# A change to a kernel

A Trainium2 kernel in raw Bass. Each change is traced through the code before it is run; then its result is given, and at the end why.

## The inputs

From the reference program:

~~~python
kernel_name = 'mk_adaln_ffn_d2_seqx_r4_9e93fd'
~~~

The reference program's inputs, by name, type and shape:

~~~text
x: float32 [32, 64, 1024]
cond_128: float32 [32, 128]
fside_S_0: float32 [64]
L0_cond_W0: float32 [128, 128]
L0_cond_b0: float32 [128]
L0_cond_W1: float32 [128, 128]
L0_cond_b1: float32 [128]
L0_cond_W2: float32 [128, 8]
L0_cond_b2: float32 [8]
L0_cond_weight: float32 [8, 64, 64, 1]
L0_cond_bias_k: float32 [8, 64]
L0_ffn_gate: float32 [8, 16]
L0_ffn_kernel: float32 [1024, 1024]
L0_ffn_bias: float32 [1024]
L0_ffn_lora_A: float32 [16, 32, 1024]
L0_ffn_lora_B: float32 [16, 1024, 32]
L0_ffn_lora_A_shared: float32 [32, 1024]
L0_ffn_lora_B_shared: float32 [1024, 32]
L1_cond_weight: float32 [64, 16, 9]
L1_cond_c_weight: float32 [64, 128]
L1_ffn_w12: float32 [2048, 1024]
L1_ffn_b12: float32 [2048]
L1_ffn_w3: float32 [1024, 1024]
L1_ffn_b3: float32 [1024]
~~~

## The kernel

This version passes the check below. Parts that the changes do not touch are left out, as marked.

~~~python
import numpy as np
import concourse.bass as bass
from concourse import mybir
from contextlib import ExitStack
F32 = mybir.dt.float32
F32R = mybir.dt.float32r
ALU = mybir.AluOpType
ACT = mybir.ActivationFunctionType
AX = mybir.AxisListType
P = 128
NB, NC, NL = 32, 64, 1024
ROWS = NB * NC
TILES = ROWS // P
KT = NL // P
HALF = 512
# ... lines 16 to 18 left out
NLORA, RANK = 16, 32
# ... lines 20 to 22 left out
PH, BLK = 8, NL // 8
CG, GRP, TAPS = 16, 4, 9
PAD = TAPS // 2
RB = ROWS // HALF
NJ = NL // P
def layered_kernel(nc, x, cond, fside, c0_w0, c0_b0, c0_w1, c0_b1, c0_w2, c0_b2, c0_weight, c0_bias_k,
                   f0_gate, f0_kernel, f0_bias, lora_a, lora_b, lora_a_s, lora_b_s,
                   c1_weight, c1_c_weight, w12, b12, w3, b3, out):
# ... lines 31 to 33 left out
    x8_dram = nc.dram_tensor("x8_scratch", [PH, CG, NB * GRP, BLK + 1], F32).ap()
    h_dram = nc.dram_tensor("h_scratch", [NJ, P, ROWS], F32).ap()
    lb_dram = nc.dram_tensor("lora_b_scratch", [NG + 1, 2, RANK, NL], F32).ap()
    r_dram = nc.dram_tensor("r_scratch", [ROWS, NL], F32).ap()
    c_dram = nc.dram_tensor("c_scratch", [2, P, 8, 256], F32).ap()
    a_dram = nc.dram_tensor("a_scratch", [NJ - 2, P, 2 * NL], F32).ap()
# ... lines 40 to 42 left out
    with ctx:
        BASE = -(-nc.sbuf_base // 64) * 64
        def at(name, shape, kb, dt=F32):
            return nc.alloc_sbuf_tensor_at(name, shape, dt, offset=BASE + int(kb * 1024))
        def sem(name):
            return ctx.enter_context(nc.semaphore(name))
        wk_hi = at("wk_hi", [P, KT, NL], 0, F32R)
        wk_lo = at("wk_lo", [P, KT, NL], 32, F32R)
# ... lines 51 to 57 left out
        x_in = [at(f"x_in{s}", [P, NL], 128 + 4 * s) for s in range(4)]
# ... lines 59 to 66 left out
        lb_1 = [at(f"lb_1{s}", [P, NL], 158.25 + 4 * s, F32R) for s in range(2)]
        lb_2 = [at(f"lb_2{s}", [P, NL], 182.25 + 4 * s, F32R) for s in range(2)]
        y_bias = at("y_bias", [P, ROWS], 166.25)
        mix = at("mix", [P, TILES, P], 174.25)
        c_bias = at("c_bias", [P, ROWS], 182.25)
        taps = at("taps", [P, GRP, 2, P], 190.25)
        f_bias = at("f_bias", [P, NL], 194.25)
        ident = at("ident", [P, P], 198.25)
        b12_s = at("b12_s", [P, 2, NJ], 198.75)
        gate_e = at("gate_e", [P, NG, R8], 199)
        raw = [at(f"raw{s}", [P, NL], k) for s, k in enumerate((199.75, 203.75, 90, 140))]
        expert = at("expert", [P, OC * NC], 152.25)
        att_s = at("att_s", [P, 4, 4, NB], 153.25)
        la_raw = at("la_raw", [P, OCT, NL], 48)
        lb_t = at("lb_t", [P, OCT, 4, PH, 32], 112)
        mix_t = at("mix_t", [P, 4 * OC, 2, NC], 144.25)
        lb_c = [[at(f"lb_c_{n}{pair}", [P, NL], k) for pair, k in enumerate(ks)]
                for n, ks in (("hi", (162.25, 186.25)), ("lo", (199.75, 203.75)))]
        wpad = at("wpad", [NC, 24, CG], 136)
        w9_raw = at("w9_raw", [NC, CG, TAPS], 137.5)
        cw_raw = at("cw_raw", [NC, ND], 138.25)
        lbs_t = at("lbs_t", [RANK, NL], 158.25)
        lbs_c = [at("lbs_hi", [RANK, NL], 170.25), at("lbs_lo", [RANK, NL], 158.25)]
        sel = at("sel", [NLORA, P], 190.25)
        yb_r, ones = at("yb_r", [P, HALF // 2], 155.25), at("ones", [P, P], 157.25)
        las_raw = at("las_raw", [RANK, NL], 186.25)
        small = iter(range(int(182.25 * 32), int(186.25 * 32)))
        def tiny(name, shape):
            k = next(small)
            for _ in range(-(-4 * int(np.prod(shape[1:])) // 32) - 1):
                next(small)
            return at(name, shape, k / 32)
        w0_s, w1_s = at("w0_s", [P, P], 138.75), at("w1_s", [P, P], 139.25)
        emb_s, emb_t = tiny("emb_s", [NB, ND]), tiny("emb_t", [ND, NB])
# ... lines 101 to 110 left out
        SLOT_KB = [8 * n for n in range(16)] + [199.75]
        cf = [at(f"cf{n}", [P, 8, 256], k) for n, k in enumerate(SLOT_KB)]
        cr = [at(f"cr{n}", [P, 8, 256], k, F32R) for n, k in enumerate(SLOT_KB)]
        x8 = [at(f"x8_{s}", [P, 2 * GRP, BLK + 1], 128 + 4.03125 * s) for s in range(6)]
        c_st = [at(f"c_st{s}", [P, 256], 194.25 + s) for s in range(4)]
        Af = [at(f"w_a_f{s}", [P, 2, PH, P], k) for s, k in enumerate((128, 152.25))]
        Alo = [at(f"w_a_lo{s}", [P, 2, PH, P], k, F32R) for s, k in enumerate((128, 152.25))]
        Sf = [at(f"w_s_f{s}", [P, 4, 4, P], k) for s, k in enumerate((136, 160.25))]
        Slo = [at(f"w_s_lo{s}", [P, 4, 4, P], k, F32R) for s, k in enumerate((136, 160.25))]
        Shi = [at(f"w_s_hi{s}", [P, 4, 4, P], k, F32R) for s, k in enumerate((144, 168.25))]
        Ahi = [at(f"w_a_hi{s}", [P, 12, P], k, F32R) for s, k in enumerate((182.25, 176.25))]
        raw2 = at("w_a_raw", [P, 2, PH, P], 24)
        raw_first = [at(f"raw_first{s}", [P, NL], 64 + 4 * s) for s in range(2)]
        s1 = [at(f"s1_{s}", [P, HALF], (190.25, 188.25)[s]) for s in range(2)]
        s2 = [at(f"s2_{s}", [P, HALF], (192.25, 194.25)[s]) for s in range(2)]
        s3 = at("s3", [P, HALF], 196.25)
        r_t = [at(f"r_t{s}", [P, NL], 199.75 + 4 * s) for s in range(2)]
        b3_s = at("b3_s", [P, NL], 90)
        QH = KT // 2
        UNITS = TILES // 2
        def operand(name, f_kb, hi_kb):
            return (at(f"w3_{name}_f", [P, QH, HALF], f_kb), at(f"w3_{name}_hi", [P, QH, HALF], hi_kb, F32R),
                    at(f"w3_{name}_lo", [P, QH, HALF], f_kb, F32R))
        B11, B21 = operand("b11", 0, 112), operand("b21", 16, 72)
        T2, T1 = operand("t2", 128, 8), operand("t1", 144, 40)
        T3, B22 = operand("t3", 48, 199.75), operand("b22", 56, 32)
        T4 = operand("t4", 120, 96)
        W3_OPS = (B11, B21, T2, T1, T3, B22, T4)
        w3_raw = [at(f"w3_raw{s}", [P, NL], 4 * s) for s in range(2)]
        w3_t = [at(f"w3_t{s}", [P, NJ, P], 16 + 4 * s) for s in range(2)]
        w3_d = [at(f"w3_d{s}", [P, QH, P], 2 * s) for s in range(4)]
        h_f = [at(f"h_f{s}", [P, NJ, 2, P], (24, 152.25)[s]) for s in range(2)]
        h_lo = [at(f"h_lo{s}", [P, NJ, 2, P], (24, 152.25)[s], F32R) for s in range(2)]
        hs_f = [at(f"hs_f{s}", [P, 4, QH, P], (136, 160.25)[s]) for s in range(2)]
        hs_lo = [at(f"hs_lo{s}", [P, 4, QH, P], (136, 160.25)[s], F32R) for s in range(2)]
        h_hi0 = [at(f"h_hi0{s}", [P, NJ, P], (182.25, 176.25)[s], F32R) for s in range(2)]
        h_hi1 = [at(f"h_hi1{s}", [P, QH, P], (186.25, 180.25)[s], F32R) for s in range(2)]
        hs_hi = [at(f"hs_hi{s}", [P, 4, QH, P], (104, 168.25)[s], F32R) for s in range(2)]
        res = [at(f"res{s}", [P, 2, NL], 80 + 8 * s) for s in range(2)]
        ps = ctx.enter_context(nc.psum_tensor("ps", [P, 8 * HALF], F32))
        def bank(n, k=1):
            return ps[:, n * HALF:(n + k) * HALF]
# ... lines 153 to 155 left out
        small_in = sem("small_in")
        gate_in, la_in, las_in = sem("gate_in"), sem("la_in"), sem("las_in")
        expert_in, fbias_in, b12_in = sem("expert_in"), sem("fbias_in"), sem("b12_in")
# ... lines 159 to 165 left out
        mix_zeroed, wpad_zeroed = sem("mix_zeroed"), sem("wpad_zeroed")
# ... lines 167 to 179 left out
        wpad_made, taps_mm, taps_made = sem("wpad_made"), sem("taps_mm"), sem("taps_made")
# ... lines 181 to 185 left out
        lora_taken = sem("lora_taken")
# ... lines 187 to 217 left out
        b3_in = sem("b3_in")
        w3_raw_in, w3_turned, w3_sum_made = sem("w3_raw_in"), sem("w3_turned"), sem("w3_sum_made")
        w3_stored = sem("w3_stored")
        w3_in = [sem(f"w3_in{n}") for n in range(7)]
        h_loaded = [sem(f"h_loaded{s}") for s in range(2)]
        r_made, r_stored = sem("r_made"), [sem(f"r_stored{s}") for s in range(2)]
        w3_hi_made, w3_lo_made = sem("w3_hi_made"), sem("w3_lo_made")
        hs_made = sem("hs_made")
        h_hi_made, h_lo_made = sem("h_hi_made"), sem("h_lo_made")
        res_loaded = [sem(f"res_loaded{s}") for s in range(2)]
        o_mm = sem("o_mm")
        out_made = sem("out_made")
        out_stored = [sem(f"out_stored{s}") for s in range(2)]
        OUT_BANK = {"x": 0, "y": 2, "w": 4}
        N_LORA = 8
# ... lines 233 to 239 stand in the diff
            if n in POOL_WK:
                eng.wait_ge(wk_lo_pool, n + 1)
            else:
                eng.wait_ge(raw_free, n + 1 - len(POOL_WK))
        lb_raw = [at(f"lb_raw{s}", [P, NL], 144.25 + 4 * s) for s in range(2)] + [at(f"lb_raw{s}", [P, NL], 74 + 4 * s) for s in (2, 3)]
        LB_FIRST, LB_NEXT = (256, 96), 48
        HALF_UNITS, GATE_UNITS, PREPS = NJ, 2 * NJ, 2 * NJ - 2
        PRODUCTS = ("b11", "b21", "t2", "t1", "t3", "b22", "t4")
        LO_A, HI_A = dict(zip(PRODUCTS, (12, 13, 4, 6, 8, 10, 0))), dict(zip(PRODUCTS, (1, 3, 5, 7, 9, 11, 2)))
        LO_B, HI_B = dict(zip(PRODUCTS, (14, 1, 5, 16, 4, 12, 8))), dict(zip(PRODUCTS, (13, 9, 6, 7, 15, 10, 11)))
        W_BLOCK = list(range(NJ)) + [7, 6, 0, 1, 2, 3, 4, 5]
        def unit_set(u):
            return 1 - u % 2 if u < HALF_UNITS else u % 2
# ... lines 253 to 259 left out
        def lb_result(n):
            return bank(LB_BANKS[n]).rearrange("p (c q b) -> p c q b", c=2, q=PH)
        def lb_part(hl, n):
            m = LB_ORDER[n]
            return (lb_c[hl][m % 2][:, :].rearrange("p (c b q) -> p c q b", c=4, q=PH)
                    [:, 2 * (m // 2):2 * (m // 2) + 2])
        lb_w = lb_dram[0:NG].rearrange("g h (k o r) n -> h o k g r n", k=2, o=2)
        def first_group_lb(eng, pair):
            eng.wait_ge(lbs_stored, 32)
            eng.wait_ge(lb_shared, 64)
            eng.wait_ge(lora_taken, 4 + pair + 3)
# ... lines 271 to 277 left out
        def _(sp):
# ... lines 279 to 286 left out
            with nc.allow_non_contiguous_dma(reason="a gate of 8 x 16"):
                sp.dma_start(gate_t[:, :], f0_gate.rearrange("g n -> n g")).then_inc(gate_in, 16)
            def load_wk(k):
                load_raw(raw_of(k), f0_kernel[k * P:(k + 1) * P, :])
# ... lines 291 to 306 left out
                for a in range(4):
                    sp.dma_start(lb_raw[c][32 * a:32 * a + 32, :].rearrange("b (n e) -> b n e", n=4),
                                 lb_v[c, a]).then_inc(lb_in[c], 16)
            sp.wait_ge(gate_mm, 1)
            load_lora_b(2)
            load_lora_b(3)
            load_raw(RAW_LBS, lora_b_s.rearrange("(b o) r -> b (o r)", b=32), rows=32)
            sp.wait_ge(mix_mm, 4)
            load_lora_b(0)
            load_lora_b(1)
            store_bias(0, yb_c, yb_stored)
            load_wk(4)
            load_wk(5)
            store_bias(1, cb_c, cb_stored)
            load_wk(6)
            load_wk(7)
            wait_slot(sp, raw_of(5))
            sp.dma_start(b3_s[:, :], b3.partition_broadcast(P)).then_inc(b3_in, 16)
            sp.wait_ge(lbs_made, 2)
            for dst, hl in ((lb_1[0][64:96, :], 0), (lb_1[0][96:128, :], 0)):
                sp.dma_start(dst.bitcast(F32), lbs_c[hl][:, :]).then_inc(lb_shared, 16)
            for hl in range(2):
                sp.dma_start(lb_dram[NG, hl], lbs_c[hl][:, :]).then_inc(lbs_stored, 16)
            sp.wait_ge(cb_stored, 16)
            for dst, hl in ((lb_2[0][64:96, :], 0), (lb_2[0][96:128, :], 1)):
                sp.dma_start(dst.bitcast(F32), lbs_c[hl][:, :]).then_inc(lb_shared, 16)
            wait_slot(sp, raw_of(KT - 2))
            load_x(3, 3)
            sp.wait_ge(taps_mm, 1)
            load_x(2, 2)
            sp.wait_ge(yb_stored, 16)
            sp.wait_ge(lbs_stored, 32)
            sp.wait_ge(lb_shared, 64)
            sp.dma_start(y_bias[:, QUART:], bias_dram[0, QUART:].partition_broadcast(P)).then_inc(bias_rest_loaded, 16)
            first_group_lb(sp, 0)
            sp.wait_ge(lora_taken, N_LORA)
            for pair in range(2):
                for hl in range(2):
                    for odd in range(2):
                        sp.dma_start(lb_w[hl, odd, pair], lb_c[hl][pair][64 * odd:64 * odd + 64, :]).then_inc(lb_stored[pair], 16)
            x8_rows = x8_dram.rearrange("k c (t n) e -> n t c k e", n=2 * GRP)
            def store_x1(t, s, made):
                sp.wait_ge(x1_made, made)
                sp.wait_ge(pads_made, 4)
                for n in range(2 * GRP):
                    sp.dma_start(x8_rows[n, ds(t, 1)].rearrange("a c k e -> (a c) k e"),
                                 slots(x1_t[s])[n * CG:(n + 1) * CG, :].rearrange("p (k e) -> p k e", e=BLK + 1)
                                 ).then_inc(x1_stored[s], 16)
                sp.wait_ge(r_made, made - 2)
                sp.dma_start(r_dram[ds(t * P, P), :], r_t[s][:, :]).then_inc(r_stored[s], 16)
            def load_lb(s, src, top):
# ... lines 358 to 389 left out
            w12_v = w12.rearrange("(h m j b) l -> h j b m l", h=2, m=4, j=NJ, b=32)
            w3_v = w3.rearrange("(c m b) l -> c b m l", c=NJ, m=4, b=32)
            def load_w12(n):
                for half in range(2):
                    if n > 1:
                        sp.wait_ge(w_free, 2 * n + half - 1)
                    for q in range(4):
                        dst = (raw if n else raw_first)[half][32 * q:32 * q + 32, :].rearrange("b (m l) -> b m l", m=4)
                        sp.dma_start(dst, w12_v[half, n, :, :, 256 * q:256 * q + 256]).then_inc(w_in[half], 16)
# ... lines 399 to 401 left out
            def load_a(n):
                if n == HALF_UNITS:
                    sp.wait_ge(g_mm, 7 * HALF_UNITS - 5)
                    sp.wait_ge(a_stored, 16 * (NJ - 2))
# ... lines 406 to 408 left out
            def load_x8(t):
# ... lines 410 to 412 left out
                for part in range(2):
                    k0 = (part * 4 + PAD) % PH
                    sp.dma_start(x8[s][part * P // 2:(part + 1) * P // 2, :, :].rearrange("p n e -> p (n e)"),
                                 x8_dram[k0:k0 + 4, :, t * 2 * GRP:(t + 1) * 2 * GRP, :].rearrange("k c n e -> (k c) (n e)")
# ... lines 417 to 419 left out
            store_x1(TILES - 4, 0, TILES - 1)
            store_x1(TILES - 3, 1, TILES)
            def load_c_bias(half):
                rows = slice(half * ROWS // 2, (half + 1) * ROWS // 2)
                sp.dma_start(c_bias[:, rows], bias_dram[1, rows].partition_broadcast(P)).then_inc(c_bias_loaded[half], 16)
            sp.wait_ge(cb_stored, 16)
            load_c_bias(0)
            sp.wait_ge(y_mm, 2 * TILES)
            sp.wait_ge(xb_made, TILES)
# ... lines 429 to 432 left out
            store_x1(TILES - 2, 0, TILES + 1)
            store_x1(TILES - 1, 1, TILES + 2)
            for s in range(2):
                sp.wait_ge(x1_stored[s], 128 * TILES // 2)
# ... lines 437 to 448 left out
            for s in range(2):
                sp.wait_ge(r_stored[s], 16 * TILES // 2)
# ... lines 451 to 473 left out
            def store_w3(k):
# ... lines 475 to 478 left out
                for i, op in enumerate((3, 4, 2, 6)):
# ... lines 480 to 489 left out
            def gate_unit(u):
                if u + 1 < NJ - 2:
# ... lines 492 to 538 left out
            def store_block(u, s, a, half, made):
                sp.wait_ge(out_made, made)
                cols = slice(half * HALF, (half + 1) * HALF)
# ... lines 542 to 545 left out
            def rows_of_out(u, s, last=False):
                store_tile(u, s, 0, u * 7 + 6)
                store_tile(u, s, 1, u * 7 + 7)
                if not last:
# ... lines 550 to 557 left out
            for a, half, n in ((0, 0, 2), (1, 1, 5), (0, 1, 6), (1, 0, 7)):
                store_block(UNITS - 1, 1, a, half, 7 * (UNITS - 1) + n)
# ... lines 560 to 562 left out
        def _(pool):
# ... lines 564 to 573 left out
            for dst, src in ((cw_raw[:, :], c1_c_weight), (w9_raw[:, :, :], c1_weight),
                             (fside_s[:, :], fside.partition_broadcast(NB))):
                pool.dma_start(dst, src).then_inc(small_in, 16)
            pool.memset(ones[:, :], 1.0).then_inc(consts_made, 1)
            pool.memset(wpad[:, :, :], 0.0).then_inc(wpad_zeroed, 1)
# ... lines 579 to 583 left out
            for k in POOL_WK:
# ... lines 585 to 589 left out
            pool.wait_ge(lora_taken, 4)
# ... lines 591 to 603 left out
            pool.wait_ge(wk_lo_made, KT - len(POOL_WK))
# ... lines 605 to 621 left out
            for t in range(TILES - 4, TILES - 2):
# ... lines 623 to 627 left out
        def _(act):
            act.sem_inc(c_taken, 8)
            act.dma_start(w0_s[:, :], c0_w0).then_inc(cond_in, 16)
            with nc.allow_non_contiguous_dma(reason="a few columns of small arrays"):
                act.dma_start(b0_s[:, :], c0_b0.rearrange("(p a) -> p a", a=1)).then_inc(cond_in, 16)
                act.dma_start(b1_s[:, :], c0_b1.rearrange("(p a) -> p a", a=1)).then_inc(mlp_in, 16)
                act.dma_start(b2_s[:, :], c0_b2.partition_broadcast(NB)).then_inc(mlp_in, 16)
# ... lines 635 to 637 left out
            def la_hi_part(n):
                act.wait_ge(lora_mm, n + 1)
                act.activation(la_hi[:, 2 * n:2 * n + 2, 0:NG * RANK],
                               bank(LA_BANKS[n]).rearrange("p (a c) -> p a c", a=2), ACT.Copy).then_inc(la_hi_made, 1)
# ... lines 642 to 649 left out
            def wk_hi_part(k):
                n = raw_of(k)
                act.wait_ge(raw_in[n % 4], 16 * (n // 4 + 1))
                act.activation(wk_hi[:, k, :], raw[n % 4][:, :], ACT.Copy).then_inc(wk_hi_made, 1)
            def split_y(t, s, a):
                act.wait_ge(u_mm, t + 1)
                for h in range(2):
                    act.wait_ge(y_taken, t * 2 + h + 1)
                    act.activation(y_hi[s][:, a, 4 * h:4 * h + 4, :].rearrange("p k r -> p (k r)"),
                                   y_f[h][:, :], ACT.Copy).then_inc(y_hi_made, 1)
            def lb_hi_part(n):
                act.wait_ge(lora_mm, 4 + n + 1)
                act.activation(lb_part(0, n).bitcast(F32R), lb_result(n), ACT.Copy).then_inc(lb_hi_made, 1)
            wk_hi_part(0)
            act.wait_ge(mix_zeroed, 1)
            act.wait_ge(mix_mm, 4)
            act.activation(mix[NC:, :, NC:].rearrange("p t (c o) -> p t c o", c=4), mix_result(1), ACT.Copy).then_inc(mix_made, 1)
            act.wait_ge(yb_mm, 1)
            act.activation(y_bias[:, 0:QUART], bank(3)[:, 0:QUART], ACT.Copy).then_inc(yb_made, 1)
            wk_hi_part(1)
            split_y(0, 0, 0)
            act.wait_ge(las_mm, 1)
            act.activation(la_hi[:, :, NG * RANK:], bank(3)[:, 0:KT * RANK].rearrange("p (k r) -> p k r", r=RANK),
# ... lines 673 to 678 stand in the diff
            act.wait_ge(lbs_turned, 1)
            act.activation(lbs_c[0][:, :].bitcast(F32R), lbs_t[:, :], ACT.Copy).then_inc(lbs_made, 1)
            la_hi_part(2)
            wk_hi_part(4)
            la_hi_part(3)
# ... lines 684 to 705 stand in the diff
                for k in range(2, 6):
                    split_y(i * 4 + k, (k // 2) % 2, k % 2)
            for k in range(2, 4):
                split_y(TILES - 4 + k, 1, k % 2)
            def c_hi_part(f, hi):
                act.activation(cr[hi][:, :, :].rearrange("p b e -> p (b e)"), cf[f][:, :, :].rearrange("p b e -> p (b e)"),
                               ACT.Copy).then_inc(c_hi_made, 1)
            def a_hi(n, half):
                s = prep_set(n)
                if n < HALF_UNITS:
                    act.wait_ge(turned, 2 * n + half + 1)
                    src = Af[s]
                else:
                    act.wait_ge(a_in, 16 * (n - HALF_UNITS + 1))
                    src = raw2
                src, dst = (src[:, 0], Ahi[s][:, 0:8]) if half == 0 else (src[:, 1, 4:], Ahi[s][:, 8:])
                act.activation(dst, src, ACT.Copy).then_inc(w_hi_made, 1)
            def s_hi(n, part):
                s, two = prep_set(n), slice(2 * part, 2 * part + 2)
                act.wait_ge(ws_made, 4 * n + 3 + part)
                act.activation(Shi[s][:, two], Sf[s][:, two], ACT.Copy).then_inc(w_hi_made, 1)
            a_hi(0, 0)
            a_hi(0, 1)
            s_hi(0, 0)
            s_hi(0, 1)
            act.wait_ge(c_taken, 8 + 8)
            c_hi_part(0, HI_A["b11"])
            c_hi_part(2, HI_A["b21"])
            for n, name in ((2, "t1"), (2, "t3"), (3, "t2"), (4, "t4"), (4, "b22")):
                act.wait_ge(c_sum_made, n)
                c_hi_part(LO_A[name], HI_A[name])
            def part_copy(u, n):
                x, y = OUT_BANK["x"] + u % 2, OUT_BANK["y"] + u % 2
                act.wait_ge(g_mm, 7 * u + (1, 3, 4)[n])
                if n < 2 and u >= 2:
                    act.wait_ge((ha_stored, hb_stored)[n][u % 2], 16 * (u // 2))
                if n == 2:
                    act.wait_ge(h_made, 4 + 2 * u - 1)
                    if u == 0:
                        for s in range(4):
                            act.wait_ge(c_stored[s], 16 * 4)
                act.activation((s1[u % 2], s2[u % 2], s3)[n][:, :], bank((x, x, y)[n]), ACT.Copy).then_inc(part_copied, 1)
            def silu(u, n):
                act.wait_ge(part_added, 3 * u + (1, 3)[n])
                dst, j = (s1, s2)[n][u % 2], block_of(u)
                act.activation(dst[:, :], dst[:, :], ACT.Silu, bias=b12_s[:, 0, j:j + 1]).then_inc(silu_made, 1)
# ... lines 752 to 780 left out
            act.wait_ge(b12_in, 16 * 8)
# ... lines 782 to 811 left out
            def w3_hi_part(n, done):
                act.wait_ge(w3_in[n], 16)
                act.wait_ge(g_mm, 7 * (GATE_UNITS - 1) + done)
                act.activation(W3_OPS[n][1][:, :, :], W3_OPS[n][0][:, :, :], ACT.Copy).then_inc(w3_hi_made, 1)
            def h_hi_part(u, s, loaded):
                act.wait_ge(h_loaded[s], loaded)
                act.activation(h_hi0[s][:, :, :], h_f[s][:, :, 0, :], ACT.Copy).then_inc(h_hi_made, 1)
                act.activation(h_hi1[s][:, :, :], h_f[s][:, QH:, 1, :], ACT.Copy).then_inc(h_hi_made, 1)
            def hs_hi_part(u, s):
                act.wait_ge(hs_made, u * 4 + 4)
                for n in range(2):
                    act.activation(hs_hi[s][:, 2 * n:2 * n + 2, :, :], hs_f[s][:, 2 * n:2 * n + 2, :, :], ACT.Copy).then_inc(h_hi_made, 1)
# ... lines 824 to 847 left out
        def _(dve):
# ... lines 849 to 856 left out
            for n, m in enumerate(m_r):
# ... lines 858 to 866 left out
            def la_lo_part(n):
                dve.wait_ge(la_hi_made, n + 1)
                dve.tensor_tensor(la_lo[:, 2 * n:2 * n + 2, 0:NG * RANK], bank(LA_BANKS[n]).rearrange("p (a c) -> p a c", a=2),
                                  la_hi[:, 2 * n:2 * n + 2, 0:NG * RANK], ALU.subtract).then_inc(lora_taken, 1)
            def wk_lo_part(k):
                dve.wait_ge(wk_hi_made, k + 1)
                dve.tensor_tensor(wk_lo[:, k, :], raw[raw_of(k) % 4][:, :], wk_hi[:, k, :], ALU.subtract).then_inc(wk_lo_made, 1)
                dve.wait_ge(wk_lo_made, k + 1 - len(POOL_WK))
                dve.sem_inc(raw_free, 1)
            dve.wait_ge(lg_mm, 1)
            link(dve.tensor_tensor(lg[:, :], bank(0)[0:NB, 128:136], b2_s[:, :], ALU.add))
            dve.reduce_max(nmax[:, :], lg[:, :], AX.X, negate=True).then_inc(nmax_made, 1)
            dve.wait_ge(exp_made, 1)
            link(dve.reciprocal(rsum[:, :], esum[:, :]))
            dve.tensor_scalar(att[:, :, :], ex[:, :].unsqueeze(2).to_broadcast([NB, NE, NPART]), rsum[:, :], None,
                              ALU.mult).then_inc(att_made, 1)
            dve.wait_ge(att_mm, 1)
            dve.tensor_tensor(att_s[:, :, :, :], bank(0)[:, 160:160 + NB].unsqueeze(1).unsqueeze(1).to_broadcast([P, 4, 4, NB]),
                              m_r[2][:, :].rearrange("p (c q) -> p q c", c=4).unsqueeze(3).to_broadcast([P, 4, 4, NB]),
                              ALU.mult).then_inc(att_taken, 1)
            dve.wait_ge(biask_in, 16)
            dve.scalar_tensor_tensor(out=yb_r[:, :].rearrange("p (b o) -> p b o", o=NC),
                                     in0=bank(0)[:, 160:160 + QUART // NC].unsqueeze(2).to_broadcast([P, QUART // NC, NC]),
# ... lines 890 to 895 stand in the diff
                                bank(4 + q)[:, 0:OC * NC].rearrange("p (o i) -> p o i", o=OC).unsqueeze(2)
                                .to_broadcast([P, OC, 2, NC])).then_inc(part_taken, 1)
            dve.wait_ge(mix_zeroed, 1)
            dve.wait_ge(mix_mm, 4)
            dve.tensor_copy(mix[0:NC, :, 0:NC].rearrange("p t (c o) -> p t c o", c=4), mix_result(0)).then_inc(mix_made, 1)
            dve.wait_ge(bias_mm, 1)
            dve.tensor_copy(yb_c[:, :], bank(0)[0:NB, 256:256 + NC]).then_inc(bias_made, 1)
            def add_bias(t, first=False):
                for h in range(2):
                    dve.wait_ge(y_mm, t * 2 + h + 1)
                    if not first:
                        dve.wait_ge(y_lo_made, t * 2 + h - 1)
                    dve.tensor_tensor(y_f[h][:, :].rearrange("p (k r) -> p k r", r=P),
                                      bank(h).rearrange("p (k r) -> p k r", r=P),
                                      y_bias[:, ds(t * P, P)].unsqueeze(1).to_broadcast([P, 4, P]), ALU.add).then_inc(y_taken, 1)
            def y_rest(t, s, a):
                for h in range(2):
                    dve.wait_ge(y_hi_made, t * 2 + h + 1)
                    dve.tensor_tensor(y_lo[s][:, a, 4 * h:4 * h + 4, :].rearrange("p k r -> p (k r)"),
                                      y_f[h][:, :], y_hi[s][:, a, 4 * h:4 * h + 4, :].rearrange("p k r -> p (k r)"),
                                      ALU.subtract).then_inc(y_lo_made, 1)
            def take_y(t, s, a):
                add_bias(t)
                y_rest(t, s, a)
            def take_z(g, s, first=False):
# ... lines 921 to 926 left out
                for top in (0, 2 * RANK):
                    a, b = slice(top, top + RANK), slice(top + RANK, top + 2 * RANK)
                    dve.tensor_tensor(z_2[s][a, :], z[a, :], z_1[s][a, :], ALU.subtract)
                    last = dve.tensor_copy(z_2[s][b, :], z_1[s][a, :])
                last.then_inc(z_taken, 1)
# ... lines 932 to 934 left out
                dve.tensor_tensor(blocks(x1_t[s]), bank(2 + 2 * s, 2).rearrange("p (b h q) -> p h q b", h=2, q=4),
                                  blocks(x1_t[s]), ALU.add).then_inc(x1_made, 1)
            def turn_lora_b(c):
                dve.wait_ge(lb_in[c], 64)
                src = lb_raw[c][:, :].rearrange("p (n q k r) -> p k q n r", n=4, q=PH, k=OCT)
                for k in range(OCT):
                    last = dve.transpose(lb_t[:, k, c], src[:, k])
                last.then_inc(lb_turned, 1)
            def lb_lo_part(n):
                dve.wait_ge(lb_hi_made, n + 1)
                dve.tensor_tensor(lb_part(1, n).bitcast(F32R), lb_result(n), lb_part(0, n), ALU.subtract).then_inc(lora_taken, 1)
            dve.wait_ge(yb_made, 1)
            add_bias(0, True)
# ... lines 948 to 963 stand in the diff
            dve.transpose(lbs_t[:, :].rearrange("p (b o q) -> p o q b", b=32, q=PH),
                          raw[RAW_LBS % 4][0:32, :].rearrange("p (o q r) -> p o q r", r=RANK, q=PH)).then_inc(lbs_turned, 1)
            dve.wait_ge(lbs_turned, 1)
            dve.sem_inc(raw_free, 1)
            la_lo_part(2)
            turn_lora_b(2)
            turn_lora_b(3)
            la_lo_part(3)
            dve.wait_ge(lora_mm, 4)
# ... lines 973 to 983 stand in the diff
            take_y(3, 1, 1)
            take_x1(0, 0)
            take_x1(1, 1)
            take_z(1, 1, True)
            def residual(t, s, free):
                dve.wait_ge(x1_made, t + 3)
                if free is not None:
                    dve.wait_ge(r_stored[s], free)
                dve.tensor_tensor(r_t[s][:, :].rearrange("p (b h q) -> p h q b", h=2, q=4), blocks(x1_t[s]),
                                  b3_s[:, :].rearrange("p (b h q) -> p h q b", h=2, q=4), ALU.add).then_inc(r_made, 1)
            dve.wait_ge(b3_in, 16)
            for pair in range(2):
# ... lines 996 to 999 left out
            def take_group(i, k):
                t, g = i * 4 + 2 * k, i * 2 + k
                take_y(t + 2, 1 - k, 0)
                take_x1(t, 0)
                residual(t, 0, i * 32 + 16 * k)
                take_y(t + 3, 1 - k, 1)
# ... lines 1006 to 1012 left out
            take_y(14, 1, 0)
            take_x1(12, 0)
            residual(12, 0, 96)
            take_y(15, 1, 1)
# ... lines 1017 to 1023 left out
            def turn_w12(n, half):
                dve.wait_ge(w_in[half], 64 * (n + 1))
                dst = Af[prep_set(n)][:, half]
                dve.transpose(dst.rearrange("p q (m b) -> p q m b", m=4),
                              (raw if n else raw_first)[half][:, :].rearrange("p (m a q) -> p q m a", m=4, q=PH)).then_inc(turned, 1)
                dve.wait_ge(turned, 2 * n + half + 1)
# ... lines 1030 to 1046 left out
            def a_lo(n, half):
                s = prep_set(n)
                dve.wait_ge(w_hi_made, 4 * n + 1 + half)
                if n < NJ - 2:
                    dve.wait_ge(a_stored, 16 * (n + 1))
                src = Af[s] if n < HALF_UNITS else raw2
                if half == 0:
# ... lines 1054 to 1063 left out
            def c_lo_part(f, hi, lo, his):
                dve.wait_ge(c_hi_made, his)
                dve.tensor_tensor(cr[lo][:, :, :].rearrange("p b e -> p (b e)"), cf[f][:, :, :].rearrange("p b e -> p (b e)"),
                                  cr[hi][:, :, :].rearrange("p b e -> p (b e)"), ALU.subtract).then_inc(c_lo_made, 1)
            def take_half(b, half, dst):
                src = bank(b % 8).rearrange("p (g q o) -> p q g o", g=GRP, q=PH)[:, 4 * half:4 * half + 4]
                return dve.tensor_tensor(dst.rearrange("p (q g o) -> p q g o", q=4, g=GRP), src,
                                         c_bias[:, b * NC:(b + 1) * NC].rearrange("p (g o) -> p g o", g=GRP)
                                         .unsqueeze(1).to_broadcast([P, 4, GRP, CG]), ALU.add)
# ... lines 1073 to 1083 left out
            dve.wait_ge(xb_made, TILES)
            dve.wait_ge(u_mm, TILES + 4)
# ... lines 1086 to 1143 left out
            def hidden_b(u):
                j = block_of(u)
                dve.wait_ge(silu_made, 2 * u + 2)
                dve.scalar_tensor_tensor(out=s2[u % 2][:, :], in0=s3[:, :], scalar=b12_s[:, 1, j:j + 1], in1=s2[u % 2][:, :],
                                         op0=ALU.add, op1=ALU.mult).then_inc(h_made, 1)
            def hidden_a(u):
# ... lines 1150 to 1152 left out
                dve.scalar_tensor_tensor(out=s1[u % 2][:, :], in0=bank(OUT_BANK["x"] + u % 2), scalar=b12_s[:, 1, j:j + 1],
                                         in1=s1[u % 2][:, :], op0=ALU.add, op1=ALU.mult).then_inc(h_made, 1)
            dve.wait_ge(b12_in, 16 * 8)
# ... lines 1156 to 1194 left out
            def turn_w3(k, s):
                dve.wait_ge(w3_raw_in, 8 * 16 * (k + 1))
                dve.transpose(w3_t[s][:, :, :].rearrange("p q (m b) -> p q m b", m=4),
                              w3_raw[s][:, :].rearrange("p (m q a) -> p q m a", m=4, q=NJ)).then_inc(w3_turned, 1)
            def w3_sums(k, part):
                b11, b21 = w3_t[0][:, 0:QH, :], w3_t[0][:, QH:, :]
                b12, b22 = w3_t[1][:, 0:QH, :], w3_t[1][:, QH:, :]
                t1, t3, t2, t4 = [w3_d[n][:, :, :] for n in range(4)]
                if part == 0:
                    dve.wait_ge(w3_turned, 2 * k + 2)
                    dve.tensor_tensor(t1, b12, b11, ALU.subtract).then_inc(w3_sum_made, 1)
                    dve.tensor_tensor(t3, b22, b12, ALU.subtract).then_inc(w3_sum_made, 1)
# ... lines 1207 to 1255 left out
            ADDS = (("x", 0, 0), ("w", 0, 0), ("x", 0, 1), ("y", 1, 1), ("x", 1, 1), ("y", 0, 1), ("x", 1, 0))
            PARTIAL = {1: 0, 4: 3, 5: 2}
            def add(u, s, n, loaded=None):
                b, a, half = ADDS[n]
# ... lines 1260 to 1264 left out
                cols = res[s][:, a, half * HALF:(half + 1) * HALF]
# ... lines 1266 to 1323 left out
        def _(pe):
# ... lines 1325 to 1327 left out
            def products(o, l_hi, l_lo, r_hi, r_lo, first, last):
                for n, (l, r) in enumerate(((l_hi, r_hi), (l_hi, r_lo), (l_lo, r_hi))):
                    for dst, src in zip(o, r):
                        ins = mm(dst, l, src, first and n == 0, last and n == 2)
                return ins
            def la_result(n):
                dst = bank(LA_BANKS[n])
                for a in range(2):
                    cols = dst[:, a * ROWS_G:(a + 1) * ROWS_G].rearrange("p (g k r) -> p k g r", k=OCT, r=R8)
                    for k in range(OCT):
                        c0 = (2 * n + a) * P
                        last = mm(cols[:, k], la_raw[:, k, c0:c0 + P], gate_e[:, :, :].rearrange("p g r -> p (g r)"),
                                  True, True)
                last.then_inc(lora_mm, 1)
# ... lines 1342 to 1361 left out
            for q in range(4):
                pe.wait_ge(part_taken, q + 1)
                for o in range(OC):
                    last = pe.transpose(bank(4 + q)[:, o * P:(o + 1) * P],
                                        mix_t[:, OC * q + o, :, :].rearrange("p d i -> p (d i)"), ident[:, :])
                last.then_inc(mix_mm, 1)
# ... lines 1368 to 1370 left out
            mm(bank(3)[:, 0:QUART], ones[:, :], yb_r[:, :], True, True).then_inc(yb_mm, 1)
            mm(bank(0)[0:NB, 256:256 + NC], att_s[:, 0, 0, :], biask_s[:, :], True, True).then_inc(bias_mm, 1)
            def small_turns():
                pe.wait_ge(small_in, 48)
                pe.wait_ge(las_in, 16)
                pe.wait_ge(yb_made, 1)
                pe.transpose(bank(2)[:, 0:NC], cw_raw[:, :], ident[0:NC, 0:NC])
                for k in range(KT):
                    last = pe.transpose(bank(3)[:, k * RANK:(k + 1) * RANK], las_raw[:, k * P:(k + 1) * P],
                                        ident[0:RANK, 0:RANK])
                last.then_inc(las_mm, 1)
            def conv_bias():
                pe.wait_ge(setup_chain, 7)
# ... lines 1384 to 1390 stand in the diff
                        last = pe.transpose(bank(6 + half)[:, q * NC:(q + 1) * NC],
                                            wpad[:, k0:k0 + PH, :].rearrange("o k c -> o (k c)"), ident[0:NC, 0:NC])
                last.then_inc(taps_mm, 1)
            def lb_result_mm(n):
                m = LB_ORDER[n]
                pe.wait_ge(lb_turned, 2 * (n // 2) + 2)
                dst = bank(LB_BANKS[n])
                for odd in range(2):
                    src = lb_t[:, 2 * (m % 2) + odd, 2 * (m // 2):2 * (m // 2) + 2].rearrange("p c q b -> p (c q b)")
                    last = mm(dst[64 * odd:64 * odd + 64, :], gate_e[:, :, :].rearrange("p g r -> p (g r)"), src,
                              True, True)
                last.then_inc(lora_mm, 1)
            def y_tile(t, slot, loaded, first=False):
                pe.wait_ge(x_loaded[slot], loaded)
                for h in range(2):
                    if not first:
                        pe.wait_ge(y_taken, t * 2 + h - 1)
                    for k in range(4):
                        c0 = (4 * h + k) * P
                        last = mm(bank(h)[:, k * P:(k + 1) * P], x_in[slot][:, c0:c0 + P],
                                  mix[:, ds(t, 1), :].rearrange("p a r -> p (a r)"), True, True)
                    last.then_inc(y_mm, 1)
            def z_group(g, s, first=False):
# ... lines 1414 to 1418 left out
                for k in range(KT):
                    mm(dst, la_g[s][:, k, :], y_hi[s][:, :, k, :], k == 0, False)
                    last = mm(dst, la_g[s][:, k, :], y_lo[s][:, :, k, :], False, k == KT - 1)
                last.then_inc(z_mm, 1)
# ... lines 1423 to 1436 left out
            def u_lora(dst, t, s, a, g):
                pe.wait_ge(z_taken, g + 1)
                rows = slice(a * P, (a + 1) * P)
                for z, b in ((z_1, lb_1), (z_2, lb_2)):
                    for half in range(2):
                        last = mm(dst[half], z[s][:, rows], b[s][:, half * HALF:(half + 1) * HALF], False, b is lb_2)
                last.then_inc(u_mm, 1)
            def first_u(a, k):
                pe.wait_ge(y_lo_made, 2 * a + 1 + k // 4)
                if k in POOL_WK:
                    pe.wait_ge(wk_lo_pool, k + 1)
                else:
                    pe.wait_ge(wk_lo_made, k + 1 - len(POOL_WK))
                return u_step(k, 0, a)
# ... lines 1451 to 1456 stand in the diff
            la_result(0)
            y_tile(1, 1, 16)
            conv_bias()
            la_result(1)
            pe.wait_ge(las_lo_made, 1)
# ... lines 1462 to 1483 stand in the diff
            y_tile(2, 2, 16)
            y_tile(3, 3, 16)
            pe.wait_ge(lb_loaded[0], LB_FIRST[0])
            u_lora(dst, 0, 0, 0, 0)
            u_lora(dst1, 1, 0, 1, 0)
            pe.wait_ge(lora_taken, N_LORA)
            z_group(1, 1)
            def group(i, k):
                t, g = i * 4 + 2 * k, i * 2 + k
                y_tile(t + 2, (2 * k + 2) % 4, i * 16 + (16 if k == 0 else 32))
                u_lora(u_tile(t, k, 0, i * LB_NEXT + LB_FIRST[k]), t, k, 0, g)
                y_tile(t + 3, (2 * k + 3) % 4, i * 16 + (16 if k == 0 else 32))
                u_lora(u_tile(t + 1, k, 1, None), t + 1, k, 1, g)
# ... lines 1497 to 1513 left out
            def convolve(b):
                t = b // 2
                if b in (2, 4):
                    pe.wait_ge(x1_made, TILES + t)
# ... lines 1518 to 1520 left out
                for g in range(GRP):
                    src, dst = x8[t % 6][:, (b % 2) * GRP + g, :], bank(b % 8)[:, g * P:(g + 1) * P]
                    mm(dst, src[:, 0:BLK], taps[:, g, 0, :], True, False)
                    last = mm(dst, src[:, 1:BLK + 1], taps[:, g, 1, :], False, True)
                last.then_inc(conv_mm, 1)
            pe.wait_ge(y_taken, 2 * TILES)
            for b in range(NB):
                convolve(b)
            def gate_product(o, left, slots, name, first):
                lo, hi = slots[0][name], slots[1][name]
                for q in range(4):
                    (l_hi, l_lo), cols = left(q), slice(q * NC, (q + 1) * NC)
                    r_hi, r_lo = cr[hi][:, :, cols], cr[lo][:, :, cols]
                    for n, (l, r) in enumerate(((l_hi, r_hi), (l_hi, r_lo), (l_lo, r_hi))):
                        last = pe.matmul(o, l, r, start=first and q == 0 and n == 0, stop=q == 3 and n == 2,
                                         skip_group_check=True)
                last.then_inc(g_mm, 1)
# ... lines 1538 to 1583 left out
            def out_product(o, left, right, first):
                for k in range(QH):
                    (l_hi, l_lo), (r_hi, r_lo) = left(k), (right[1][:, k, :], right[2][:, k, :])
                    for n, (l, r) in enumerate(((l_hi, r_hi), (l_hi, r_lo), (l_lo, r_hi))):
                        last = pe.matmul(o, l, r, start=first and k == 0 and n == 0, stop=k == QH - 1 and n == 2,
                                         skip_group_check=True)
                last.then_inc(o_mm, 1)
# ... lines 1591 to 1632 left out
def kernel(**inputs):
# ... lines 1634 to 1636 left out
    arrays, args = {}, []
    for name in _INS:
        a = np.ascontiguousarray(inputs[name])
        arrays[f"in_{name}"] = a
        args.append(nc.dram_tensor(f"in_{name}", a.shape, mybir.dt.from_np(a.dtype), kind="ExternalInput").ap())
    out = nc.dram_tensor("out", (NB, NC, NL), F32, kind="ExternalOutput").ap()
    layered_kernel(nc, *args, out)
    r = run_bass_kernel_spmd(nc, [arrays], core_ids=[0])
    return r.results[0]["out"]
~~~

## The check

Each version is built for the chip and then run in the instruction-level simulator with its race detector on. The run must end, and the outputs must be finite and agree with the reference within bounds. A version can fail by a data race, a semaphore race, a deadlock, NaN or inf, wrong values, a read of memory that it has not written, or a refusal by the build. The simulator fills memory that was never written with NaN and refuses most reads of bytes that still belong to an earlier tile.

## Change 1, to the kernel above

~~~diff
--- before.py
+++ after.py
@@ -233,7 +233,7 @@
         LA_BANKS, LB_BANKS = (4, 5, 6, 7), (0, 1, 6, 7)
         RAW_LBS, QUART = 4, HALF // 2
         LB_ORDER = (2, 3, 0, 1)
-        POOL_WK = (0, 1, 2)
+        POOL_WK = (0,)
         def raw_of(k):
             return k if k < RAW_LBS else k + 1
         def wait_slot(eng, n):
@@ -673,6 +673,11 @@
                            ACT.Copy).then_inc(las_hi_made, 1)
             wk_hi_part(2)
             la_hi_part(0)
+            act.wait_ge(taps_mm, 1)
+            for half in range(2):
+                last = act.activation(taps[:, :, half, :].rearrange("p g (q o) -> p g q o", q=PH),
+                                      bank(6 + half).rearrange("p (q g o) -> p g q o", q=PH, g=GRP), ACT.Copy)
+            last.then_inc(taps_made, 1)
             split_y(1, 0, 1)
             wk_hi_part(3)
             la_hi_part(1)
@@ -684,22 +689,18 @@
             wk_hi_part(5)
             with nc.allow_non_contiguous_dma(reason="a few columns of small arrays"):
                 act.dma_start(f_bias[:, :], f0_bias.partition_broadcast(P)).then_inc(fbias_in, 16)
-                for m in range(4):
-                    for h in range(2):
-                        act.dma_start(b12_s[32 * m:32 * m + 32, h, :],
-                                      b12.rearrange("(h m j b) -> h m b j", h=2, m=4, j=NJ)[h, m]).then_inc(b12_in, 16)
             wk_hi_part(6)
             wk_hi_part(7)
-            act.wait_ge(taps_mm, 1)
-            for half in range(2):
-                last = act.activation(taps[:, :, half, :].rearrange("p g (q o) -> p g q o", q=PH),
-                                      bank(6 + half).rearrange("p (q g o) -> p g q o", q=PH, g=GRP), ACT.Copy)
-            last.then_inc(taps_made, 1)
             for n in range(4):
                 lb_hi_part(n)
             first_group_lb(act, 1)
             split_y(2, 1, 0)
             split_y(3, 1, 1)
+            with nc.allow_non_contiguous_dma(reason="a few columns of small arrays"):
+                for m in range(4):
+                    for h in range(2):
+                        act.dma_start(b12_s[32 * m:32 * m + 32, h, :],
+                                      b12.rearrange("(h m j b) -> h m b j", h=2, m=4, j=NJ)[h, m]).then_inc(b12_in, 16)
             for k in range(4, 6):
                 split_y(k, (k // 2) % 2, k % 2)
             with act.Fori(1, 3) as i:
@@ -890,6 +891,9 @@
                                      scalar=m_r[2][:, 0:1],
                                      in1=biask_s[:, :].unsqueeze(1).to_broadcast([P, QUART // NC, NC]),
                                      op0=ALU.mult, op1=ALU.mult).then_inc(yb_spread, 1)
+            dve.wait_ge(wpad_zeroed, 1)
+            dve.wait_ge(small_in, 48)
+            dve.tensor_copy(wpad[:, 8:8 + TAPS, :], w9_raw[:, :, :].rearrange("o c k -> o k c")).then_inc(wpad_made, 1)
             for q in range(4):
                 dve.wait_ge(part_mm, q + 1)
                 dve.tensor_copy(mix_t[:, OC * q:OC * (q + 1), :, :],
@@ -948,16 +952,16 @@
             dve.wait_ge(las_mm, 1)
             link(dve.tensor_copy(cw_t[:, :], bank(2)[:, 0:NC]))
             y_rest(0, 0, 0)
-            dve.wait_ge(wpad_zeroed, 1)
-            dve.wait_ge(small_in, 48)
-            dve.tensor_copy(wpad[:, 8:8 + TAPS, :], w9_raw[:, :, :].rearrange("o c k -> o k c")).then_inc(wpad_made, 1)
+            wk_lo_part(1)
             dve.wait_ge(las_hi_made, 1)
             dve.tensor_tensor(la_lo[:, :, NG * RANK:], bank(3)[:, 0:KT * RANK].rearrange("p (k r) -> p k r", r=RANK),
                               la_hi[:, :, NG * RANK:], ALU.subtract).then_inc(las_lo_made, 1)
             la_lo_part(0)
             dve.wait_ge(bias_mm, 2)
             dve.tensor_tensor(cb_c[:, :], bank(2)[0:NB, NC:2 * NC], fside_s[:, :], ALU.add).then_inc(bias_made, 1)
-            take_y(1, 0, 1)
+            add_bias(1)
+            wk_lo_part(2)
+            y_rest(1, 0, 1)
             wk_lo_part(3)
             la_lo_part(1)
             dve.wait_ge(raw_in[RAW_LBS % 4], 16 * (RAW_LBS // 4 + 1))
@@ -973,11 +977,13 @@
             wk_lo_part(4)
             turn_lora_b(0)
             turn_lora_b(1)
+            lb_lo_part(0)
+            lb_lo_part(1)
             wk_lo_part(5)
+            lb_lo_part(2)
+            lb_lo_part(3)
             wk_lo_part(6)
             wk_lo_part(7)
-            for n in range(4):
-                lb_lo_part(n)
             take_z(0, 0, True)
             dve.wait_ge(bias_rest_loaded, 16)
             take_y(2, 1, 0)
@@ -1384,7 +1390,6 @@
                 mm(bank(2)[0:NB, NC:2 * NC], emb_t[:, :], cw_t[:, :], True, True).then_inc(bias_mm, 1)
             def turn_taps():
                 pe.wait_ge(wpad_made, 1)
-                pe.wait_ge(lora_taken, 4)
                 for half in range(2):
                     for q in range(PH):
                         k0 = 8 + 8 * half - q
@@ -1451,6 +1456,7 @@
             pe.wait_ge(mix_made, 2)
             pe.wait_ge(bias_made, 1)
             y_tile(0, 0, 16, True)
+            turn_taps()
             small_turns()
             pe.wait_ge(gate_made, 1)
             pe.wait_ge(la_in, 16 * OCT)
@@ -1462,22 +1468,20 @@
             pe.wait_ge(bias_made, 2)
             first_u(0, 0)
             first_u(0, 1)
+            pe.wait_ge(taps_made, 1)
             la_result(2)
             first_u(0, 2)
             la_result(3)
             pe.wait_ge(lora_taken, 2)
             for k in range(3):
                 first_u(1, k)
-            for k in range(3, 5):
-                dst, dst1 = first_u(0, k), first_u(1, k)
-            turn_taps()
             lb_result_mm(0)
             lb_result_mm(1)
-            dst, dst1 = first_u(0, 5), first_u(1, 5)
-            pe.wait_ge(taps_made, 1)
+            dst, dst1 = first_u(0, 3), first_u(1, 3)
+            pe.wait_ge(lora_taken, 4)
             lb_result_mm(2)
             lb_result_mm(3)
-            for k in range(6, 8):
+            for k in range(4, 8):
                 dst, dst1 = first_u(0, k), first_u(1, k)
             pe.wait_ge(lora_taken, 4 + 3)
             z_group(0, 0, True)
~~~

### Trace

1. Hunks in order.
- `POOL_WK` shrinks from (0, 1, 2) to (0,). This alters every wait built on `len(POOL_WK)`: `raw_free`, `wk_lo_made`, `wk_lo_pool`.
- ACT: the `taps` copy out of banks 6 and 7 moves up, to just after `la_hi_part(0)`. The `b12_s` loads move down, behind `split_y(3, 1, 1)`.
- DVE: the `wpad` copy moves up, ahead of the `mix_t` copies.
- DVE: `wk_lo_part(1)` and `wk_lo_part(2)` are added; `take_y(1, 0, 1)` is split into `add_bias(1)` and `y_rest(1, 0, 1)`.
- DVE: `lb_lo_part(0)` and `(1)` move ahead of `wk_lo_part(5)`; `(2)` and `(3)` move ahead of `wk_lo_part(6)`. All four used to follow `wk_lo_part(7)`.
- PE: `turn_taps` loses its `lora_taken` 4 wait and moves to just after `y_tile(0, 0, 16, True)`. `taps_made` is now awaited before `la_result(2)`. `lb_result_mm(0)` and `(1)` come before `first_u(0, 3)`; `lora_taken` 4 is awaited before `lb_result_mm(2)`.

2. Do the slot counts still agree? `wait_slot` waits for `raw_free, n + 1 - len(POOL_WK)`, that is n for raw 1 and up. The increments run in DVE order: `wk_lo_part(1)`, `(2)`, `(3)` give 1, 2, 3; the LoRA-b `sem_inc` gives 4 for raw 4; parts 4 to 7 give 5 to 8 for raws 5 to 8. Inside `wk_lo_part(k)` the wait `wk_lo_made, k + 1 - len(POOL_WK)` is k, and parts 1 to 7 give 1 to 7. `first_u` uses the same number. Pool's `KT - len(POOL_WK)` is 7, which is reached. The counts match.

3. Does the early `turn_taps` harm banks 6 and 7? The last users before it are the mixture transposes and their two copies. PE waits `mix_made, 2` before `y_tile(0, ...)`, so both copies have finished. Afterwards `la_result(2)` and `(3)` write banks 6 and 7 behind `pe.wait_ge(taps_made, 1)`, and the `lb_result_mm` calls that reuse them follow `pe.wait_ge(lora_taken, 4)`. That closes both banks.

4. Source and destination of the taps. `wpad` (136 to 137.5 KB) is zeroed by Pool, and DVE waits `wpad_zeroed` and `small_in, 48` before copying; PE waits `wpad_made, 1`. `taps` starts at 190.25 KB, where `sel` also lies. Is `sel` finished with? The line that reads it is left out. ACT writes `taps` only after `la_hi_part(0)`, whose `lora_mm` 1 comes from `la_result(0)`, and PE issues that behind `gate_made`. Nothing printed shows a conflict.

5. Is there a cycle around the new waits? ACT awaits `taps_mm` after `la_hi_part(0)`; PE passes `turn_taps` and `la_result(0)` without needing `taps_made`. `first_u(0, 1)` needs `wk_lo_made` 1 from `wk_lo_part(1)`, which needs `wk_hi_made` 2, and ACT issues that before `split_y(0, 0, 0)`. `wk_lo_part(2)` needs 3, issued before `la_hi_part(0)`. `y_rest(1, 0, 1)` needs `split_y(1, 0, 1)`, which needs `y_taken` 4 from `add_bias(1)`, now ahead of it. No cycle here.

6. Banks 0 and 1 for `lb_result_mm(0)` and `(1)`: `first_u(1, 0)` before them waits `y_lo_made` 3, and DVE produces that after both adds of `add_bias(1)`, so the banks have been read. `y_tile(2, 2, 16)` rewrites them behind `lora_taken` 7, when lo parts 0 to 2 are done. Closed.

7. Does the DVE stop at `lb_lo_part(0)`? It needs `lb_hi_made` 1. ACT gives that after `wk_hi_part(7)`, which needs raw 8. SP loads raw 8 into the slot of raw 4, behind `raw_free` 4, already given before `la_lo_part(2)`. Raws 6 and 7 need 2 and 3, given as well. `lora_mm` 5 comes from `lb_result_mm(0)`, whose `lb_turned` 2 is met by `turn_lora_b(2)` and `(3)`. The DVE gets through. It also follows that ACT has read raw 8 by then, so raw 8 is already in its slot.

8. Where do the lo parts land? `lb_c` places "lo" at `(199.75, 203.75)`. `lb_part(1, n)` picks pair `m % 2` with `LB_ORDER = (2, 3, 0, 1)`. n=0: m=2, pair 0, c 2 to 3, the upper 512 columns of 199.75 KB. n=1: pair 1, 203.75 KB. n=2: m=0, pair 0, the lower 512 columns. n=3: pair 1.
`raw` slots lie at `(199.75, 203.75, 90, 140)`, so slots 0 and 1 are the same bytes. Which raws are still live there?
- Slot 1 last held raw 5 (k=4), read by `wk_lo_part(4)` before the lo parts. Harmless.
- `wk_lo_part(5)` reads raw 6 in slot 2 and `wk_lo_part(6)` raw 7 in slot 3. Harmless.
- `wk_lo_part(7)` reads `raw[raw_of(7) % 4]` = `raw[8 % 4]` = slot 0, at 199.75 KB. By then `lb_lo_part(0)` and `(2)` have overwritten all 1024 columns.

9. Is this caught as a race? The load of raw 8 is ordered before ACT's `wk_hi_part(7)` by `raw_in`, and ACT's later `lb_hi_made` is awaited by the overwriting DVE instruction; the Trainium skill gives ScalarE a strict FIFO queue. Between the overwrite and the read on DVE, `wk_lo_part(5)` and `(6)` each wait on their own `wk_lo_made`. The skill warns that a same-engine read after write needs such a wait or an intervening instruction; both are there. The accesses are therefore ordered, and the bytes are written and finite.

10. The effect: `wk_lo[:, 7, :]` becomes the LoRA residual minus `wk_hi[:, 7, :]` instead of a rounding residue. In `products`, `l_hi * r_hi` plus `l_hi * r_lo` then nearly cancels the k=7 block. One eighth of the contraction with `f0_kernel` drops out of every tile, far beyond a rounding error.

11. The `b12_s` loads still total 8 × 16, which `act.wait_ge(b12_in, 16 * 8)` expects; nothing printed reads `b12_s` before that.

12. Weighing: counts, banks and waits hold in the printed lines. The overwrite of raw 8 is certain on every schedule, being fixed by DVE program order, and is ordered by semaphores. The forecast is finite but wrong values.

Verdict before the run: it gives wrong values (chance of passing: 4 in 100).

### Result

The version read memory that it had not written, or went out of bounds.

~~~text
RuntimeError: Attempt to read data for sbuf tensor raw0_83 (id: 40) accessed memory that's potentially conflicting with
  - lb_c_lo0_94 (line 46, 
~~~

## Trying a fix

Step 8 already found this fault: `raw0_83` is the slot at 199.75 KB from which `wk_lo_part(7)` reads raw 8, and `lb_c_lo0_94` is the destination of `lb_lo_part(0)` there. The message is cut after `line 46,`. The finiteness argued in step 9 does not satisfy the check, which refuses the read itself.

~~~diff
--- before.py
+++ after.py
@@ -978,11 +978,9 @@
             turn_lora_b(0)
             turn_lora_b(1)
-            lb_lo_part(0)
-            lb_lo_part(1)
             wk_lo_part(5)
-            lb_lo_part(2)
-            lb_lo_part(3)
             wk_lo_part(6)
             wk_lo_part(7)
+            for n in range(4):
+                lb_lo_part(n)
             take_z(0, 0, True)
             dve.wait_ge(bias_rest_loaded, 16)
~~~

Every read of raw 8 now precedes the overwrite of 199.75 KB. The order 5, 6, 7 keeps the `wk_lo_made` self-waits satisfiable, and the order 0 to 3 keeps `lora_taken` 7 and 8 meaning the same parts. Parts 5 to 7 need only `wk_hi_made` 6 to 8, which ACT gives before `lb_hi_part(0)`, so no cycle appears. The early `taps` write over `sel` rests on left-out lines and could hide a second fault, but its waits look sufficient. Chance of passing: 86 in 100.

The patched version passed the check.

The run confirms that putting `wk_lo_part(5)` to `(7)` ahead of the four `lb_lo_part` calls satisfies the check; nothing was run on a chip. The patch cures the fault, since the last read of raw 8 comes before the overwrite. It gives up one part of the change, the interleaving of the LoRA lo parts with the last `wk_lo_part` calls. The other hunks stand but were not proven one by one, the early `taps` copy over `sel` included.

## Why change 1 failed

The deciding rule comes from the check's text: most reads of bytes that now belong to another tile are refused, whatever orders the accesses. Before the change, DVE program order together with the `wk_lo_made` wait inside `wk_lo_part(7)` protected slot 0, because the loop over `lb_lo_part` came after `wk_lo_part(7)`. A chip would be harmed too: in the failing version `wk_lo[:, 7, :]` is computed from LoRA values (not run).

The trace in hindsight. Step 12 and the verdict went wrong, not the tracing of the bytes; step 9 asked only whether the overwrite is a race. Step 1 has a slip without effect on the verdict: the `wk_lo_pool` waits are not built on `len(POOL_WK)` but chosen by `n in POOL_WK` and `k in POOL_WK`, with the counts `n + 1` and `k + 1`. It said "The accesses are therefore ordered, and the bytes are written and finite", and step 12 forecast "finite but wrong values". The assumption was that an ordered overwrite lets the run reach the comparison. The check printed above "refuses most reads of bytes that still belong to an earlier tile", and it treats two separate allocations at one offset in that way, before any output is compared. Steps 8 and 9 had every fact needed about the bytes.

A recount leaves these standing: `raw_free` 1 to 8, `wk_lo_made` 1 to 7, `y_lo_made` 3 for `first_u(1, 0)`, the bank reuse in steps 3 and 6, and the columns in step 8. Step 10 describes what a chip would compute, not what the simulator reports. The patched version showed no second fault.

To carry over. When a reorder moves a write to one allocation ahead of the last read of another whose bytes overlap it, list what those bytes still hold. If live data is overwritten, forecast this checker's refusal of the stale-name read, which it gives for most such reads, even when semaphores order the accesses and the values are finite.
